# A change to a kernel

A Trainium2 kernel in raw Bass. Each change is traced through the code before it is run; then its result is given, and at the end why.

## The inputs

From the reference program:

~~~python
kernel_name = 'mk_gps_d2_gnn_r8_18c931'
~~~

The reference program's inputs, by name, type and shape:

~~~text
x: float32 [6250, 256]
src: int32 [100000]
dst: int32 [100000]
edge_weight: float32 [100000]
L0_gnn_W_l: float32 [256, 256]
L0_gnn_b_l: float32 [256]
L0_gnn_W_r: float32 [256, 256]
L0_gnn_b_r: float32 [256]
L0_gnn_att: float32 [8, 32]
L0_gnn_bias: float32 [256]
L0_mix_Wq: float32 [256, 256]
L0_mix_bq: float32 [256]
L0_mix_Wk: float32 [256, 256]
L0_mix_bk: float32 [256]
L0_mix_Wv: float32 [256, 256]
L0_mix_bv: float32 [256]
L0_mix_Wfc: float32 [256, 256]
L0_mix_bfc: float32 [256]
L0_ffn_Wg: float32 [256, 8]
L0_ffn_bg: float32 [8]
L0_ffn_W1: float32 [8, 256, 512]
L0_ffn_b1: float32 [8, 512]
L0_ffn_W2: float32 [8, 512, 256]
L0_ffn_b2: float32 [8, 256]
L1_gnn_W1: float32 [256, 64]
L1_gnn_b1: float32 [64]
L1_gnn_W2: float32 [64, 256]
L1_gnn_b2: float32 [256]
L1_mix_w_qkv: float32 [256, 768]
L1_mix_b_qkv: float32 [768]
L1_mix_kln_g: float32 [32]
L1_mix_kln_b: float32 [32]
L1_mix_vln_g: float32 [32]
L1_mix_vln_b: float32 [32]
L1_mix_w1: float32 [256, 256]
L1_mix_b1: float32 [256]
L1_mix_w2: float32 [256, 256]
L1_mix_b2: float32 [256]
L1_ffn_gate_w: float32 [256, 8]
L1_ffn_gate_b: float32 [8]
L1_ffn_w1: float32 [8, 256, 1024]
L1_ffn_b1: float32 [8, 1024]
L1_ffn_w2: float32 [8, 1024, 256]
L1_ffn_b2: float32 [8, 256]
~~~

## The kernel

This version passes the check below. Parts that the changes do not touch are left out, as marked.

~~~python
from contextlib import ExitStack
import numpy as np
import concourse.bass as bass
from concourse import mybir
ALU = mybir.AluOpType
ACT = mybir.ActivationFunctionType
AX = mybir.AxisListType
F32 = mybir.dt.float32
BF16 = mybir.dt.bfloat16
I32 = mybir.dt.int32
U32 = mybir.dt.uint32
P = 128
N = 6250
D = 256
E = 100000
H = 8
HC = D // H
KC = D // P
NB = (N + P - 1) // P
LAST = N - (NB - 1) * P
NP = NB * P
NT = (E + P - 1) // P
EP = NT * P
GS = 8
# ... lines 25 to 45 left out
UN = 2 * P
# ... lines 47 to 53 left out
RW = 2 * D + 2
TW = D + 2
# ... lines 56 to 59 left out
        self.eng, self.sem, self.base, self.n, self.first = eng, sem, 0, 0, 0
# ... lines 61 to 63 left out
    def sync(self):
        self.eng.wait_ge(self.sem, self.base + self.n)
    def begin(self, per):
        self.first, self.per, self.n = self.base + self.n, per, 0
# ... lines 68 to 72 left out
def pipeline(eng, count, unroll, *stages):
# ... lines 74 to 79 left out
    first = -(-most // unroll) + 1
    last = min(n for _, _, n in stages) // unroll
    if last - first < 2:
        first = last = 0
# ... lines 84 to 100 left out
def edge_steps(nc, m, a):
    with ExitStack() as ctx:
        def sb(name, shape, dt=F32):
            return ctx.enter_context(nc.sbuf_tensor("es_" + name, shape, dt))
# ... lines 105 to 114 left out
        ones = sb("ones", [1, P])
# ... lines 116 to 140 left out
        bank = [ps(f"bank{i}") for i in range(4)]
# ... lines 142 to 385 left out
    def sb(name, shape):
        return ctx.enter_context(nc.sbuf_tensor("pn_" + name, shape, F32))
# ... lines 388 to 400 left out
def project_nodes(nc, m, a):
    with ExitStack() as ctx:
        def sb(name, shape, dt=F32):
            return ctx.enter_context(nc.sbuf_tensor("pn_" + name, shape, dt))
# ... lines 405 to 413 left out
        xt = sb("xt", [P, 2, D])
        xls = sb("xls", [P, 2, LW])
        bank = [ctx.enter_context(nc.psum_tensor(f"pn_bank{i}", [P, 512], F32)) for i in range(8)]
# ... lines 417 to 423 left out
        with nc.Block() as block:
# ... lines 425 to 509 left out
            def _(pe):
# ... lines 511 to 537 left out
                def gram(k, u, r):
                    rows = LAST if isinstance(k, int) and k == NB - 1 else P
                    first, final = isinstance(k, int) and k == 0, isinstance(k, int) and k == NB - 1
# ... lines 541 to 546 left out
def score_edges(nc, m, a):
    with ExitStack() as ctx:
        def sb(name, shape, dt=F32):
            return ctx.enter_context(nc.sbuf_tensor("se_" + name, shape, dt))
        def ps(name, shape, dt=F32):
# ... lines 552 to 556 left out
        dlb, place = sb("dlb", [P, 2, GS * P], BF16), sb("place", [P, 1])
# ... lines 558 to 570 left out
        with nc.Block() as block:
# ... lines 572 to 603 left out
            def _(dve):
# ... lines 605 to 633 left out
                def scores(q, n, i):
# ... lines 635 to 639 left out
                    ex = m.ex[:, bass.ds(g * GS * H, GS * H)].rearrange("p (k h) -> p k h", h=H)
# ... lines 641 to 682 left out
def normalise_edges(nc, m, a):
    with ExitStack() as ctx:
        def sb(name, shape, dt=F32):
            return ctx.enter_context(nc.sbuf_tensor("ne_" + name, shape, dt))
# ... lines 687 to 690 left out
        bank = [ctx.enter_context(nc.psum_tensor(f"ne_bank{i}", [P, 512], F32)) for i in range(4)]
# ... lines 692 to 706 left out
        with nc.Block() as block:
# ... lines 708 to 733 left out
            def _(sp):
# ... lines 735 to 742 left out
                slots = m.buf1_d.rearrange("(q p b) d -> q p b d", p=P, b=16)
# ... lines 744 to 912 left out
        def sb(name, shape, dt=F32):
            return ctx.enter_context(nc.sbuf_tensor("ae_" + name, shape, dt))
# ... lines 915 to 1011 left out
def expert_loads0(m, a):
    part = lambda c: slice(c * P, (c + 1) * P)
    first = [(m.w1_0[:, c, e * F0:(e + 1) * F0], a["L0_ffn_W1"][e, part(c), :]) for c in range(KC) for e in range(NE)]
    second = [(m.w2_0[c][:, e * D:(e + 1) * D], a["L0_ffn_W2"][e, part(c), :]) for c in range(F0 // P) for e in range(NE)]
    return first + second
def attend_and_route0(nc, m, a):
    with ExitStack() as ctx:
        def sb(name, shape, dt=F32):
            return ctx.enter_context(nc.sbuf_tensor("ar_" + name, shape, dt))
        G = 7
        NGR = NB // G
# ... lines 1023 to 1025 left out
        xt, disp = sb("xt", [P, 4, D]), sb("disp", [P, 2, G, TW])
        score, mask1, mask2, both, cand = (sb(n, [P, G, NE]) for n in ("score", "mask1", "mask2", "both", "cand"))
# ... lines 1028 to 1031 left out
        token, tri, blank = sb("token", [P, NB]), sb("tri", [P, P]), sb("blank", [P, TW])
# ... lines 1033 to 1039 left out
        bank = [ctx.enter_context(nc.psum_tensor(f"ar_bank{i}", [P, 512], F32)) for i in range(8)]
# ... lines 1041 to 1044 left out
        sent = [s["sent0"], s["sent1"]]
        def rows_of(k):
            return m.acc[:, k, 0:D]
        def gates(g):
            return bank[6][:, 64 * (g % 2):64 * (g % 2) + G * NE].rearrange("p (b e) -> p b e", e=NE)
        def ranks(g):
            return bank[7][:, 128 * (g % 2):128 * (g % 2) + G * NE]
        def totals(g):
            return bank[7][:, 128 * (g % 2) + 64:128 * (g % 2) + 64 + G * NE]
        with nc.Block(no_gpsimd_drain=True) as block:
# ... lines 1055 to 1079 left out
            def _(pool):
# ... lines 1081 to 1098 left out
                for g in range(NGR):
# ... lines 1100 to 1102 left out
                    for i in range(G):
                        k = G * g + i
                        for e in range(2):
                            nc.gpsimd.indirect_dma_start(m.buf0_d, bass.IndirectOffsetOnAxis(ap=m.slots[:, e, k:k + 1], axis=0),
                                                         disp[:, g % 2, i, :], None, bounds_check=m.buf0_d.shape[0] - 1,
                                                         oob_is_err=False).then_inc(sent[g % 2], 16)
# ... lines 1109 to 1111 left out
            def _(dve):
# ... lines 1113 to 1117 left out
                def finish(k):
                    dve.wait_ge(s["mixed"], k + 1)
                    V.tensor_tensor(rows_of(k), rows_of(k), bank[k % 3][:, 0:D], ALU.add).then_inc(s["res_ready"], 1)
                def stats(k):
                    dve.wait_ge(s["res_ready"], k + 1)
                    V.bn_stats(m.st[:, k, :], rows_of(k)).then_inc(s["stat"], 1)
                def variance(g):
                    part = slice(G * g, G * g + G)
# ... lines 1126 to 1137 left out
                def normalise(g):
                    part = slice(G * g, G * g + G)
                    dve.wait_ge(s["std"], g + 1)
                    c.did(V.reciprocal(m.rstd[:, part], m.tmp1[:, part]))
                    if g >= 2:
                        dve.wait_ge(sent[g % 2], 32 * G * (g // 2))
                    V.tensor_copy(disp[:, g % 2, :, TW - 2], token[:, part]).then_inc(s["t_ready"], 1)
# ... lines 1145 to 1161 left out
                def choose(g):
                    present = wide(valid[:, G * g:G * g + G])
                    dve.wait_ge(s["g_made"], G * (g + 1))
                    V.tensor_tensor(score[:, :, :], gates(g), bg[:, :].unsqueeze(1).to_broadcast([P, G, NE]), ALU.add).then_inc(s["g_back"], 1)
                    dve.wait_ge(s["g_back"], g + 1)
                    top_one(mask1)
                    V.tensor_scalar(disp[:, g % 2, :, TW - 1], least[:, :], float(NE), None, ALU.add).then_inc(s["f_ready"], 1)
                    c.sync()
                    c.did(V.scalar_tensor_tensor(score[:, :, :], mask1[:, :, :], MASKED, score[:, :, :], ALU.mult, ALU.add))
                    c.sync()
                    dve.wait_ge(s["f_ready"], g + 1)
                    top_one(mask2)
                    c.did(V.tensor_tensor(mask1[:, :, :], mask1[:, :, :], present, ALU.mult))
                    c.sync()
                    c.did(V.tensor_tensor(mask2[:, :, :], mask2[:, :, :], present, ALU.mult))
                    c.sync()
                    V.tensor_tensor(both[:, :, :], mask1[:, :, :], mask2[:, :, :], ALU.add).then_inc(s["counted"], 1)
                def place(g):
                    now = incl[:, g % 2, :, :]
                    flat = lambda t: t.rearrange("p e b -> p (e b)")
                    by_block = lambda t: t.rearrange("p (b e) -> p b e", e=NE)
                    slot = score
                    dve.wait_ge(s["totals"], g + 1)
                    c.did(V.tensor_copy(tot[:, :, :], totals(g).rearrange("p (b e) -> p e b", e=NE)))
                    c.sync()
                    c.did(V.tensor_tensor(tot[:, :, 0], tot[:, :, 0], start[:, :] if g == 0 else incl[:, (g - 1) % 2, :, G - 1], ALU.add))
                    c.sync()
                    c.did(V.tensor_tensor_scan(flat(now), flat(notfirst[:, :, :]), flat(tot[:, :, :]), 0.0, ALU.mult, ALU.add))
                    c.sync()
                    c.did(V.tensor_tensor(slot[:, :, :], now.rearrange("p e b -> p b e"), by_block(totals(g)), ALU.subtract))
                    c.sync()
                    c.did(V.tensor_tensor(slot[:, :, :], slot[:, :, :], by_block(ranks(g)), ALU.add))
                    c.sync()
                    for e, mask in enumerate((mask1, mask2)):
                        c.did(V.tensor_tensor(mask[:, :, :], mask[:, :, :], slot[:, :, :], ALU.mult))
                    c.sync()
                    for e, mask in enumerate((mask1, mask2)):
                        c.did(V.tensor_reduce(sf[:, e, :], mask[:, :, :], AX.X, ALU.add))
                    c.sync()
                    V.tensor_tensor(m.slots[:, :, G * g:G * g + G], sf[:, :, :],
                                    absent[:, G * g:G * g + G].unsqueeze(1).to_broadcast([P, 2, G]), ALU.add).then_inc(s["slots"], 1)
# ... lines 1203 to 1258 left out
            def _(act):
                nc.scalar.activation(m.tmp1[:, :], m.tmp0[:, :], ACT.Sqrt).then_inc(s["sqrt"], 1)
                loads = expert_loads0(m, a)
                def normal_turned(k):
# ... lines 1263 to 1265 left out
                    nc.scalar.copy(xt[:, k % 4, :], bank[4 + k % 2][:, 0:D]).then_inc(s["xt_ready"], 1)
                def load_experts(n0, n1):
                    for out, w in loads[n0:n1]:
                        act.dma_start(out, w).then_inc(s["experts"], 16)
# ... lines 1270 to 1277 left out
                act.dma_start(m.b1_0, a["L0_ffn_b1"].rearrange("e (f p) -> p (e f)", p=P), allow_slow_non_contiguous=True)\
                    .then_inc(s["experts"], 16)
                act.wait_ge(s["experts"], 16 * (len(loads) + 1))
            @block.tensor
            def _(pe):
                def mix(k):
# ... lines 1284 to 1289 left out
                    nc.tensor.matmul(bank[k % 3][:, 0:D], m.ident[:, :], xs[k % RX], start=False, stop=True).then_inc(s["mixed"], 1)
# ... lines 1291 to 1298 left out
                def gate(k):
                    g, i = k // G, k % G
                    pe.wait_ge(s["xt_ready"], k + 1)
                    if i == 0 and g >= 2:
                        pe.wait_ge(s["g_back"], g - 1)
# ... lines 1304 to 1310 left out
                for g in range(NGR + 1):
# ... lines 1312 to 1318 left out
                    if g >= 1:
                        gate(G * g - 1)
                        pe.wait_ge(s["counted"], g)
                        if g >= 3:
                            pe.wait_ge(s["slots"], g - 2)
                        flat = both[:, :, :].rearrange("p b e -> p (b e)")
                        nc.tensor.matmul(ranks(g - 1), tri[:, :], flat, start=True, stop=True)
                        nc.tensor.matmul(totals(g - 1), m.ones[:, :], flat, start=True, stop=True).then_inc(s["totals"], 1)
def experts0(nc, m, a):
    with ExitStack() as ctx:
        def sb(name, shape, dt=F32):
            return ctx.enter_context(nc.sbuf_tensor("e0_" + name, shape, dt))
        FC = F0 // P
        w1, b1, w2, b2 = m.w1_0, m.b1_0, m.w2_0, m.b2_0
        xs, xt = sb("xs", [P, 2, 2, TW]), sb("xt", [P, 2, KC, UN])
# ... lines 1334 to 1336 left out
        bank = [ctx.enter_context(nc.psum_tensor(f"e0_bank{i}", [P, 512], F32)) for i in range(8)]
# ... lines 1338 to 1343 left out
        with nc.Block(no_gpsimd_drain=True) as block:
# ... lines 1345 to 1384 left out
            def _(pool):
                for j in range(T0):
# ... lines 1387 to 1389 left out
                    for t in range(2):
                        nc.gpsimd.indirect_dma_start(m.y0_d, bass.IndirectOffsetOnAxis(ap=idx[:, j, t:t + 1], axis=0), y[:, j % 2, t, :],
                                                     None, bounds_check=2 * NP - 1, oob_is_err=False).then_inc(y_out[j % 2], 16)
# ... lines 1393 to 1395 left out
            def _(act):
                def evacuate(j, u, r):
# ... lines 1398 to 1400 left out
                    nc.scalar.copy(xt[:, u, :, :].rearrange("p c n -> p (c n)"), xt_ps[u][:, :]).then_inc(s["xt_ready"], 1)
# ... lines 1402 to 1447 left out
def combine_and_project(nc, m, a):
    with ExitStack() as ctx:
        def sb(name, shape, dt=F32):
            return ctx.enter_context(nc.sbuf_tensor("cp_" + name, shape, dt))
        G = 7
        NGR = NB // G
        y = sb("y", [P, 2, 2, G, D])
        w1 = sb("w1", [P, KC, MH])
        xn, xt = sb("xn", [P, G, D]), sb("xt", [P, G, D])
        bank = [ctx.enter_context(nc.psum_tensor(f"cp_bank{i}", [P, 512], F32)) for i in range(6)]
# ... lines 1458 to 1462 left out
        with nc.Block() as block:
            @block.sync
            def _(sp):
# ... lines 1466 to 1472 left out
                def store(g, u, r):
                    sp.wait_ge(s["xt_ready"], G * (g + 1))
                    sp.dma_start(m.xnt_d[bass.ds(g * G, G)].rearrange("b p d -> p b d"), xt[:, :, :]).then_inc(s["xt_stored"], 16)
                    sp.wait_ge(s["t_ready"], g + 1)
# ... lines 1477 to 1479 left out
                sp.wait_ge(s["xt_stored"], 16 * NGR)
                sp.wait_ge(s["stored"], 16 * NGR)
            @block.vector
            def _(dve):
# ... lines 1484 to 1519 left out
                def scale(g, u, r):
                    dve.wait_ge(s["h_made"], G * (g + 1))
                    V.tensor_tensor(m.table[:, bass.ds(g * G, G), :], bank[4 + u][:, 0:G * MH].rearrange("p (b n) -> p b n", n=MH),
                                    m.dinv[:, bass.ds(g * G, G)].unsqueeze(2).to_broadcast([P, G, MH]), ALU.mult).then_inc(s["t_ready"], 1)
                pipeline(dve, NGR, 2, (0, combine), (1, scale))
            @block.scalar
            def _(act):
                def finish(g, u, r):
                    act.wait_ge(s["var"], g + 1)
                    nc.scalar.activation(group(m.tmp1, g), group(m.tmp0, g), ACT.Sqrt).then_inc(s["std"], 1)
                    for i in range(G):
                        k = g * G + i
                        act.wait_ge(s["xt_made"], k + 1)
                        if at_least(g, 1):
                            act.wait_ge(s["h_made"], k - (G - 1))
                            if i == 0:
                                act.wait_ge(s["xt_stored"], 16 * g)
                        nc.scalar.copy(xt[:, i, :], bank[i % 4][:, 0:D]).then_inc(s["xt_ready"], 1)
                pipeline(act, NGR, 2, (0, finish))
            @block.tensor
            def _(pe):
# ... lines 1541 to 1548 left out
                def project(g, u, i):
                    k = g * G + i
                    pe.wait_ge(s["xt_ready"], k + 1)
                    if i == 0 and at_least(g, 2):
                        pe.wait_ge(s["t_ready"], g - 1)
# ... lines 1554 to 1565 left out
def convolve(nc, m, a, which):
    with ExitStack() as ctx:
        def sb(name, shape, dt=F32):
            return ctx.enter_context(nc.sbuf_tensor(f"v{which}_" + name, shape, dt))
# ... lines 1570 to 1572 left out
        xt = sb("xt", [P, D])
        bank = [ctx.enter_context(nc.psum_tensor(f"v{which}_bank{i}", [P, 512], F32)) for i in range(8)]
        s = {n: m.sem(f"v{which}_" + n) for n in "in0 in1 tiles_in oh_ready summed added started xt_in weights".split()}
# ... lines 1576 to 1600 left out
        with nc.Block() as block:
# ... lines 1602 to 1616 left out
            def _(sp):
# ... lines 1618 to 1647 left out
                def load(k, u, r):
                    if at_least(k, 1):
                        sp.wait_ge(mixed, k)
                    sp.dma_start(xt[:, :], block_rows(m.xnt_d, k)).then_inc(s["xt_in"], 16)
# ... lines 1652 to 1660 left out
            def _(dve):
# ... lines 1662 to 1727 left out
                def finish(k, u, r):
                    dve.wait_ge(s["xb_ready"], k + 1)
                    dve.wait_ge(s["out_made"], k + 1)
                    V.tensor_tensor(xb[:, :], xb[:, :], bank[3][:, 0:D], ALU.add).then_inc(s["mixed"], 1)
                    dve.wait_ge(s["mixed"], k + 1)
                    res = of_block(m.acc, k)[:, 0:D]
                    V.tensor_tensor(res, res, xb[:, :], ALU.add).then_inc(s["res_ready"], 1)
                def refresh():
                    dve.wait_ge(s["added"], NS)
                    part = lambda t, c: t[:, 7 * c:7 * c + 7, :]
                    dinv = lambda c: m.dinv[:, 7 * c:7 * c + 7].unsqueeze(2).to_broadcast([P, 7, MH])
                    n = NB // 7
                    for c in range(n + 2):
                        if c < n:
                            V.tensor_tensor(part(m.agg, c), part(m.agg, c), dinv(c), ALU.mult).then_inc(s["scaled"], 1)
                        if 0 <= c - 1 < n:
                            dve.wait_ge(s["scaled"], c)
                            V.tensor_tensor(part(m.agg, c - 1), part(m.agg, c - 1), b1row[:, :].unsqueeze(1).to_broadcast([P, 7, MH]),
                                            ALU.add).then_inc(s["biased"], 1)
                        if 0 <= c - 2:
                            dve.wait_ge(s["biased"], c - 1)
                            V.scalar_tensor_tensor(part(m.table, c - 2), part(m.agg, c - 2), 0.0, dinv(c - 2),
# ... lines 1750 to 1778 left out
                else:
                    fold()
                    dve.wait_ge(s["weights"], 32)
                    pipeline(dve, NR, 1, conv[0], conv[1], (1, normalise, NB), conv[2], conv[3], (1, finish, NB))
            @block.scalar
            def _(act):
# ... lines 1785 to 1794 left out
                def gelu(k, u, r):
# ... lines 1796 to 1798 left out
                    for q in range(KC):
                        last = nc.scalar.activation(ht[:, q, :], bank[2][:, q * P:(q + 1) * P], ACT.Gelu, bias=m.c2[:, q:q + 1])
                    last.then_inc(s["ht_ready"], 1)
                if which == 0:
                    pipeline(act, NB, 1, (1, root), (0, square))
                    act.wait_ge(s["kv_used"], NB)
                    for q in range(KC):
                        nc.scalar.copy(m.gram[:, q, 0:P + 1], bank[4 + q][:, 0:P + 1]).then_inc(s["sums_out"], 1)
                        nc.scalar.copy(m.gram[:, q, P + 1:2 * P + 1], bank[6 + q][:, 0:P]).then_inc(s["sums_out"], 1)
# ... lines 1808 to 1812 left out
            def _(pe):
# ... lines 1814 to 1824 left out
                def project(k, u, r):
# ... lines 1826 to 1828 left out
                    for q in range(KC):
                        last = nc.tensor.matmul(bank[2][:, :], xt[:, q * P:(q + 1) * P],
                                                wkv[:, q, :, :, :].rearrange("p t h d -> p (t h d)"), start=(q == 0), stop=(q == KC - 1))
                    last.then_inc(s["kv_made"], 1)
                def sum_kv(k, u, r):
                    rows_ = LAST if isinstance(k, int) and k == NB - 1 else P
                    first, final = isinstance(k, int) and k == 0, isinstance(k, int) and k == NB - 1
                    pe.wait_ge(s["kn_ready"], 2 * k + 2)
                    for q in range(KC):
                        nc.tensor.matmul(bank[4 + q][:, 0:P + 1], vn[0:rows_, q * P:(q + 1) * P], kn[0:rows_, q, :],
                                         start=first, stop=final)
                        last = nc.tensor.matmul(bank[6 + q][:, 0:P], m.ones[0:rows_, :], kn[0:rows_, q, 0:P],
                                                start=first, stop=final)
                    last.then_inc(s["kv_used"], 1)
                def up(k, u, r):
# ... lines 1844 to 1846 left out
                    for j in range(KC):
                        for q in range(KC):
                            last = nc.tensor.matmul(bank[2][:, j * P:(j + 1) * P], m.m2[:, q, j * P:(j + 1) * P],
                                                    xt[:, q * P:(q + 1) * P], start=(q == 0), stop=(q == KC - 1))
# ... lines 1851 to 1878 left out
                    pe.wait_ge(s["weights"], 32)
                    pipeline(pe, NR, 1, even, (1, down, NB), (0, up, NB), odd)
def finish_and_route1(nc, m, a):
    with ExitStack() as ctx:
# ... lines 1883 to 1893 stand in the diff
        notfirst, start, limit = sb("notfirst", [P, NE, G]), sb("start", [P, NE]), sb("limit", [P, NE])
        valid, absent = sb("valid", [P, NB]), sb("absent", [P, NB])
        token, tri = sb("token", [P, NB]), sb("tri", [P, P])
# ... lines 1897 to 1904 stand in the diff
            return bank[6][:, 64 * (g % 2):64 * (g % 2) + G * NE].rearrange("p (b e) -> p b e", e=NE)
        def ranks(g):
            return bank[7][:, 128 * (g % 2):128 * (g % 2) + G * NE]
        def totals(g):
            return bank[7][:, 128 * (g % 2) + 64:128 * (g % 2) + 64 + G * NE]
        with nc.Block(no_gpsimd_drain=True) as block:
            @block.sync
            def _(sp):
                for g in range(NGR):
                    b0, b1 = G * g, min(G * g + G, NB - 1)
                    sp.wait_ge(s["res_ready"], G * (g + 1))
                    sp.dma_start(m.out[b0 * P:b1 * P, :].rearrange("(b p) d -> p b d", p=P), m.acc[:, b0:b1, 0:D]).then_inc(s["res_out"], 16)
                sp.dma_start(m.out[(NB - 1) * P:N, :], m.acc[0:LAST, NB - 1, 0:D]).then_inc(s["res_out"], 16)
                sp.wait_ge(s["res_out"], 16 * (NGR + 1))
            @block.gpsimd
            def _(pool):
                nc.gpsimd.memset(tri[:, :], 1.0).then_inc(s["masks"], 1)
# ... lines 1922 to 1925 left out
                nc.gpsimd.iota(token[:, :], [[P, NB]], base=0, channel_multiplier=1,
# ... lines 1927 to 1932 left out
                nc.gpsimd.affine_select(out=tri[:, :], in_=tri[:, :], compare_op=ALU.is_ge, fill=0.0, base=-1,
# ... lines 1934 to 1938 left out
                for g in range(NGR):
                    pool.wait_ge(s["r_ready"], G * (g + 1))
                    pool.wait_ge(s["xn_ready"], G * (g + 1))
                    pool.wait_ge(s["t_ready"], g + 1)
                    pool.wait_ge(s["p_ready"], g + 1)
                    pool.wait_ge(s["slots"], g + 1)
# ... lines 1945 to 1954 stand in the diff
                V = nc.vector
                V.memset(us[:, :, :, MH:P], 0.0).then_inc(s["ones"], 1)
                dve.wait_ge(s["ones"], 1)
                V.memset(us[:, :, :, MH], 1.0).then_inc(s["ones"], 1)
                def scale(g):
                    part = slice(G * g, G * g + G)
                    if g >= 2:
                        dve.wait_ge(s["ut_made"], G * (g - 1))
                    V.tensor_tensor(us[:, g % 2, :, 0:MH], m.agg[:, part, :], m.dinv[:, part].unsqueeze(2).to_broadcast([P, G, MH]),
                                    ALU.mult).then_inc(s["u_ready"], 1)
                def finish(k):
                    dve.wait_ge(s["made"], k + 1)
                    V.scalar_tensor_tensor(rows_of(k), bank[2 + k % 2][:, 0:D], 0.0, rows_of(k), ALU.max, ALU.add).then_inc(s["res_ready"], 1)
                def stats(k):
                    dve.wait_ge(s["res_ready"], k + 1)
                    V.bn_stats(m.st[:, k, :], rows_of(k)).then_inc(s["stat"], 1)
                def variance(g):
                    part = slice(G * g, G * g + G)
                    st, mean, tmp0, tmp1 = m.st[:, part, :], m.mean[:, part], m.tmp0[:, part], m.tmp1[:, part]
# ... lines 1974 to 1981 left out
                    c.did(V.scalar_tensor_tensor(tmp0, tmp0, D / 4.0, tmp1, ALU.mult, ALU.add))
                    c.sync()
                    V.tensor_scalar(tmp0, tmp0, 1.0 / D, EPS, ALU.mult, ALU.add).then_inc(s["var"], 1)
                def normalise(g):
# ... lines 1986 to 1994 stand in the diff
                    part = slice(G * g, G * g + G)
                    wide = lambda t: t[:, :].unsqueeze(2).to_broadcast([P, G, NE])
# ... lines 1997 to 2013 stand in the diff
                def place(g):
                    part = slice(G * g, G * g + G)
                    now = incl[:, g % 2, :, :]
                    flat = lambda t: t.rearrange("p e b -> p (e b)")
# ... lines 2018 to 2066 stand in the diff
                loads = [(w1_[:, e, c, :], a["L1_ffn_w1"][e, c * P:(c + 1) * P, :]) for e in range(2) for c in range(KC)]
                loads += [(w2_[:, e, f, :], a["L1_ffn_w2"][e, f * P:(f + 1) * P, :]) for e in range(2) for f in range(F1 // P)]
                def turned(k):
                    act.wait_ge(s["ut_made"], k + 1)
                    if k >= 4:
                        act.wait_ge(s["made"], k - 3)
                    nc.scalar.copy(ut[:, k % 4, :], bank[k % 2][:, 0:P]).then_inc(s["ut_ready"], 1)
                def normal_turned(k):
                    act.wait_ge(s["xt_made"], k + 1)
                    if k >= 4:
                        act.wait_ge(s["g_made"], k - 3)
# ... lines 2078 to 2113 stand in the diff
            def _(pe):
                def turn(k):
                    pe.wait_ge(s["u_ready"], k // G + 1)
                    if k >= 2:
                        pe.wait_ge(s["ut_ready"], k - 1)
                    nc.tensor.matmul(bank[k % 2][:, 0:P], us[:, k // G % 2, k % G, :], m.ident[:, :], start=True, stop=True).then_inc(s["ut_made"], 1)
# ... lines 2120 to 2123 left out
                    nc.tensor.matmul(bank[2 + k % 2][:, 0:D], ut[:, k % 4, :], w2[:, :], start=True, stop=True).then_inc(s["made"], 1)
                def turn_normal(k):
                    pe.wait_ge(s["xn_ready"], k + 1)
                    if k >= 2:
# ... lines 2128 to 2140 stand in the diff
                    last.then_inc(s["g_made"], 1)
                pe.wait_ge(s["ones"], 2)
# ... lines 2143 to 2166 stand in the diff
            m.big0[:, at + 2 * W:at + 4 * W].rearrange("p (u f d) -> p u f d", u=2, d=D))
def load_expert_weights1(eng, m, a, u, e, loaded):
    w1, w2 = weights1(m)
    eng.dma_start(w1[:, u, :, :], a["L1_ffn_w1"][bass.ds(e, 1)].rearrange("a (c p) f -> p (a c) f", p=P)).then_inc(loaded, 16)
    eng.dma_start(w2[:, u, :, :], a["L1_ffn_w2"][bass.ds(e, 1)].rearrange("a (f p) d -> p (a f) d", p=P)).then_inc(loaded, 16)
def experts1(nc, m, a):
    with ExitStack() as ctx:
        def sb(name, shape, dt=F32):
            return ctx.enter_context(nc.sbuf_tensor("e1_" + name, shape, dt))
        FC, UT = F1 // P, CT // 2
        UR = UT * P
# ... lines 2178 to 2182 left out
        room = [m.ex[:, i * UT * RW:(i + 1) * UT * RW] for i in range(3)] + [m.big0[:, 0:UT * RW]]
        xs, xt = [one.rearrange("p (t d) -> p t d", d=RW) for one in room], sb("xt", [P, KC, UR])
# ... lines 2185 to 2187 left out
        bank = [ctx.enter_context(nc.psum_tensor(f"e1_bank{i}", [P, 512], F32)) for i in range(8)]
        xt_ps, h_ps, y_ps = bank[0:2], bank[2:5], bank[5:8]
        s = {n: m.sem("e1_" + n) for n in ("biases w0 w1 x0 x1 x2 x3 y0 y1 xt_made xt_ready h_made h_ready down "
                                           "y_made y_ready indexed finished issued chain").split()}
        w_in, y_out = [s["w0"], s["w1"]], [s["y0"], s["y1"]]
        x_in = [s[f"x{u}"] for u in range(4)]
        with nc.Block(no_gpsimd_drain=True) as block:
            @block.sync
            def _(sp):
# ... lines 2197 to 2200 left out
                def load(j, v, r):
                    if at_least(j, 4):
                        sp.wait_ge(s["finished"], j - 3)
                    sp.dma_start(xs[v], m.buf1_d[bass.ds(j * UR, UR), :].rearrange("(t p) d -> p t d", p=P)).then_inc(x_in[v], 16)
# ... lines 2205 to 2210 left out
            def _(pool):
                def scatter(j, v, r):
# ... lines 2213 to 2217 left out
                    for t in range(UT):
                        nc.gpsimd.indirect_dma_start(m.out, bass.IndirectOffsetOnAxis(ap=idx[:, u, t:t + 1], axis=0),
                                                     y[:, u, t, :], None, bounds_check=N - 1, oob_is_err=False).then_inc(y_out[u], 16)
# ... lines 2221 to 2224 left out
            def _(dve):
                V = nc.vector
                def turned(j, v, r):
# ... lines 2228 to 2234 left out
                    for q in range(KC):
                        V.tensor_copy(xt[:, q, :], xt_ps[q][:, :]).then_inc(s["xt_ready"], 1)
                def finish(j, v, r):
                    e, u = 2 * r + v // 2, v % 2
                    if at_least(j, 2):
                        dve.wait_ge(y_out[u], 16 * UT * (2 * r + v // 2))
                    for t in range(UT):
                        dve.wait_ge(s["y_made"], UT * j + t + 1)
                        V.tensor_tensor(y[:, u, t, :], y_ps[(UT * v + t) % 2][:, 0:D], of_block(b2, e), ALU.add).then_inc(s["y_ready"], 1)
                    V.tensor_copy(idx[:, u, :], xs[v][:, :, RW - 1]).then_inc(s["indexed"], 1)
                    dve.wait_ge(s["y_ready"], UT * (j + 1))
                    c.at(j)
                    yu = y[:, u, :, :]
                    c.did(V.tensor_tensor(yu, yu, xs[v][:, :, 2 * D].unsqueeze(2).to_broadcast([P, UT, D]), ALU.mult))
                    c.sync()
                    c.did(V.tensor_tensor(bad[:, 0], yu, yu, ALU.not_equal))
                    c.did(V.tensor_scalar(bad[:, 1], yu, FMAX, None, ALU.is_gt))
                    c.did(V.tensor_scalar(bad[:, 2], yu, -FMAX, None, ALU.is_lt))
                    for i in range(3):
                        c.sync()
                        dve.sem_inc(s["issued"], 1)
                        c.did(V.copy_predicated(yu, bad[:, i], consts[:, i:i + 1].unsqueeze(2).to_broadcast([P, UT, D])))
                    c.sync()
                    V.tensor_tensor(yu, xs[v][:, :, D:2 * D], yu, ALU.add).then_inc(s["finished"], 1)
# ... lines 2259 to 2264 left out
                pipeline(dve, NU, 4, (0, turned), (1, finish))
            @block.scalar
            def _(act):
                def relu(j, v, r):
# ... lines 2269 to 2271 left out
                    for f in range(FC):
                        act.wait_ge(s["h_made"], FC * j + f + 1)
                        nc.scalar.activation(ht[:, f, 0:used[v % 2]], h_ps[f % 2][:, 0:used[v % 2]], ACT.Relu,
                                             bias=b1e[:, v // 2, f:f + 1]).then_inc(s["h_ready"], 1)
                pipeline(act, NU, 4, (0, relu))
            @block.tensor
            def _(pe):
                def turn(j, v, r):
# ... lines 2280 to 2282 left out
                    for q in range(KC):
                        for t in range(UT):
                            last = nc.tensor.transpose(xt_ps[q][:, t * P:(t + 1) * P], xs[v][:, t, q * P:(q + 1) * P], m.ident[:, :])
                    last.then_inc(s["xt_made"], 1)
                def up(j, v, r):
# ... lines 2288 to 2291 left out
                    for f in range(FC):
                        if f >= 2 or at_least(j, 1):
                            pe.wait_ge(s["h_ready"], FC * j + f - 1)
                        for q in range(KC):
                            last = nc.tensor.matmul(h_ps[f % 2][:, 0:n], w1[:, u, q, f * P:(f + 1) * P], xt[:, q, 0:n],
                                                    start=(q == 0), stop=(q == KC - 1))
                        last.then_inc(s["h_made"], 1)
                def down(j, v, r):
# ... lines 2300 to 2308 left out
                    nc.tensor.transpose(xt_ps[0][0:1, 0:P], m.ident[:, 0:1], m.ident[:, :]).then_inc(s["down"], 1)
                pipeline(pe, NU, 4, (1, up), (0, turn), (1, down))
def memory(nc, ctx):
    m = Chip()
    def sb(name, shape, dt=F32):
        return ctx.enter_context(nc.sbuf_tensor(name, shape, dt))
    def dram(name, shape, dt=F32):
# ... lines 2316 to 2325 left out
    m.ident, m.iota, m.ones = sb("ident", [P, P]), sb("iota", [P, P]), sb("ones", [P, P])
# ... lines 2327 to 2337 left out
    m.buf1_d = dram("buf1_d", [NE * CT * P, RW])
    m.dinv, m.prob, m.st, m.e8 = sb("dinv", [P, NB]), sb("prob", [P, NB]), sb("st", [P, NB, 6]), sb("e8", [P, NE])
    m.slots, m.erow, m.etab = sb("slots", [P, 2, NB], U32), sb("erow", [P, T0]), sb("etab", [1, T0], I32)
    m.rrow, m.rtab = sb("rrow", [1, T0]), sb("rtab", [1, T0], I32)
    m.xj_d = dram("xj_d", [2 * NG, P, GS // 2 * LW])
    m.ex = sb("ex", [P, NS * H])
# ... lines 2344 to 2405 left out
~~~

## The check

Each version is built for the chip and then run in the instruction-level simulator with its race detector on. The run must end, and the outputs must be finite and agree with the reference within bounds. A version can fail by a data race, a semaphore race, a deadlock, NaN or inf, wrong values, a read of memory that it has not written, or a refusal by the build. The simulator fills memory that was never written with NaN and refuses most reads of bytes that still belong to an earlier tile. The race detector takes semaphore waits and drains, with what follows from them, as order. Queue order serves between TensorE's matmuls and transposes, except in the row-tile case below; on another engine it does not order a compute instruction's write after an earlier compute instruction's read, whatever the distance. It also counts as data races, when nothing orders them, two engines on one PSUM bank and 32-partition quadrant, reads included; two matmuls from different row tiles of one tiling mode into one bank and quadrant; and two Pool instructions in which different Q7 cores both read or both write the same 16 partitions, the cores being counted from each operand's start partition. A wait on an engine's compute instruction covers its earlier compute instructions. Most reads of SBUF or PSUM bytes last written under another tensor's name are refused, padding included.

## Change 1, to the kernel above

~~~diff
--- before.py
+++ after.py
@@ -1883,11 +1883,13 @@
         def sb(name, shape, dt=F32):
             return ctx.enter_context(nc.sbuf_tensor("fr_" + name, shape, dt))
         G = 7
-        NGR = NB // G
+        NGR, DG, CHOSEN = NB // G, 3, 3
         w2, wg, bg = m.last_w2, m.last_wg, m.last_bg
         ut, us = sb("ut", [P, 4, P]), sb("us", [P, 2, G, P])
         shift = sb("shift", [P, NB])
-        xt, disp = sb("xt", [P, 4, D]), sb("disp", [P, 2, G, RW])
+        xt, pair = sb("xt", [P, 4, D]), sb("disp", [P, 2, G, RW])
+        third = m.ex[:, 0:G * RW].rearrange("p (g d) -> p g d", d=RW)
+        disp = [pair[:, 0], pair[:, 1], third]
         score, mask, cand, gap = (sb(n, [P, G, NE]) for n in ("score", "mask", "cand", "gap"))
         best, least, sf = sb("best", [P, G]), sb("least", [P, G]), sb("sf", [P, G])
         tot, incl = sb("tot", [P, NE, G]), sb("incl", [P, 2, NE, G])
@@ -1897,8 +1899,8 @@
         bank = [ctx.enter_context(nc.psum_tensor(f"fr_bank{i}", [P, 512], F32)) for i in range(8)]
         s = {n: m.sem("fr_" + n) for n in ("masks ones u_ready ut_made ut_ready made res_ready stat chain var std xn_ready "
                                            "xt_made xt_ready g_made g_back l_in exped counted totals t_ready p_ready r_ready slots shifted "
-                                           "sent0 sent1 experts res_out").split()}
-        sent = [s["sent0"], s["sent1"]]
+                                           "sent0 sent1 sent2 experts res_out").split()}
+        sent = [s["sent0"], s["sent1"], s["sent2"]]
         def rows_of(k):
             return m.acc[:, k, 0:D]
         def gates(g):
@@ -1945,10 +1947,10 @@
                     for i in range(G):
                         k = G * g + i
                         nc.gpsimd.indirect_dma_start(m.buf1_d, bass.IndirectOffsetOnAxis(ap=m.slots[:, 0, k:k + 1], axis=0),
-                                                     disp[:, g % 2, i, :], None, bounds_check=m.buf1_d.shape[0] - 1,
-                                                     oob_is_err=False).then_inc(sent[g % 2], 16)
-                for u in range(2):
-                    pool.wait_ge(sent[u], 16 * G * ((NGR + 1 - u) // 2))
+                                                     disp[g % DG][:, i, :], None, bounds_check=m.buf1_d.shape[0] - 1,
+                                                     oob_is_err=False).then_inc(sent[g % DG], 16)
+                for u in range(DG):
+                    pool.wait_ge(sent[u], 16 * G * ((NGR + DG - 1 - u) // DG))
             @block.vector
             def _(dve):
                 c = Chain(dve, s["chain"])
@@ -1986,9 +1988,9 @@
                     part = slice(G * g, G * g + G)
                     dve.wait_ge(s["std"], g + 1)
                     c.did(V.reciprocal(m.rstd[:, part], m.tmp1[:, part]))
-                    if g >= 2:
-                        dve.wait_ge(sent[g % 2], 16 * G * (g // 2))
-                    V.tensor_copy(disp[:, g % 2, :, RW - 1], token[:, part]).then_inc(s["t_ready"], 1)
+                    if g >= DG:
+                        dve.wait_ge(sent[g % DG], 16 * G * (g // DG))
+                    V.tensor_copy(disp[g % DG][:, :, RW - 1], token[:, part]).then_inc(s["t_ready"], 1)
                     c.sync()
                     V.scalar_tensor_tensor(shift[:, part], m.mean[:, part], -1.0, m.rstd[:, part], ALU.mult, ALU.mult).then_inc(s["shifted"], 1)
                 def choose(g):
@@ -1997,17 +1999,23 @@
                     e8 = m.e8[:, :].unsqueeze(1).to_broadcast([P, G, NE])
                     dve.wait_ge(s["g_made"], G * (g + 1))
                     V.tensor_tensor(score[:, :, :], gates(g), bg[:, :].unsqueeze(1).to_broadcast([P, G, NE]), ALU.add).then_inc(s["g_back"], 1)
+                    yield
                     dve.wait_ge(s["g_back"], g + 1)
                     c.did(V.tensor_reduce(best[:, :], score[:, :, :], AX.X, ALU.max))
+                    yield
                     c.sync()
                     c.did(V.tensor_tensor(cand[:, :, :], score[:, :, :], wide(best), ALU.is_equal))
                     V.tensor_tensor(gap[:, :, :], score[:, :, :], wide(best), ALU.subtract).then_inc(s["l_in"], 1)
+                    yield
                     c.sync()
                     c.did(V.tensor_tensor(cand[:, :, :], cand[:, :, :], e8, ALU.mult))
+                    yield
                     c.sync()
                     c.did(V.tensor_reduce(least[:, :], cand[:, :, :], AX.X, ALU.min))
+                    yield
                     c.sync()
                     c.did(V.tensor_tensor(mask[:, :, :], e8, wide(least), ALU.is_equal))
+                    yield
                     c.sync()
                     V.tensor_tensor(mask[:, :, :], mask[:, :, :], valid[:, part].unsqueeze(2).to_broadcast([P, G, NE]), ALU.mult)\
                         .then_inc(s["counted"], 1)
@@ -2018,49 +2026,64 @@
                     over, slot = score, cand
                     dve.wait_ge(s["totals"], g + 1)
                     c.did(V.tensor_copy(tot[:, :, :], totals(g).rearrange("p (b e) -> p e b", e=NE)))
+                    yield
                     c.sync()
                     c.did(V.tensor_tensor(tot[:, :, 0], tot[:, :, 0], start[:, :] if g == 0 else incl[:, (g - 1) % 2, :, G - 1], ALU.add))
+                    yield
                     c.sync()
                     c.did(V.tensor_tensor_scan(flat(now), flat(notfirst[:, :, :]), flat(tot[:, :, :]), 0.0, ALU.mult, ALU.add))
+                    yield
                     c.sync()
                     c.did(V.tensor_tensor(slot[:, :, :], now.rearrange("p e b -> p b e"), totals(g).rearrange("p (b e) -> p b e", e=NE), ALU.subtract))
+                    yield
                     c.sync()
                     c.did(V.tensor_tensor(slot[:, :, :], slot[:, :, :], ranks(g).rearrange("p (b e) -> p b e", e=NE), ALU.add))
+                    yield
                     c.sync()
                     c.did(V.tensor_tensor(over[:, :, :], slot[:, :, :], limit[:, :].unsqueeze(1).to_broadcast([P, G, NE]), ALU.is_ge))
+                    yield
                     c.sync()
                     c.did(V.scalar_tensor_tensor(slot[:, :, :], over[:, :, :], 1.0e6, slot[:, :, :], ALU.mult, ALU.add))
+                    yield
                     c.sync()
                     c.did(V.tensor_tensor(slot[:, :, :], mask[:, :, :], slot[:, :, :], ALU.mult))
+                    yield
                     c.sync()
                     c.did(V.tensor_reduce(sf[:, :], slot[:, :, :], AX.X, ALU.add))
                     dve.wait_ge(s["exped"], g + 1)
                     c.did(V.tensor_reduce(best[:, :], gap[:, :, :], AX.X, ALU.add))
+                    yield
                     c.sync()
                     c.did(V.reciprocal(m.prob[:, part], best[:, :]))
                     V.tensor_tensor(m.slots[:, 0, part], sf[:, :], absent[:, part], ALU.add).then_inc(s["slots"], 1)
-                    c.sync()
-                    V.tensor_copy(disp[:, g % 2, :, RW - 2], m.prob[:, part]).then_inc(s["p_ready"], 1)
+                    yield
+                    c.sync()
+                    V.tensor_copy(disp[g % DG][:, :, RW - 2], m.prob[:, part]).then_inc(s["p_ready"], 1)
                 scale(0)
                 scale(1)
                 dve.wait_ge(s["masks"], 10)
                 c.did(V.tensor_scalar(absent[:, :], valid[:, :], -1.0, -1.0e6, ALU.add, ALU.mult))
-                for g in range(NGR + 1):
+                for g in range(NGR + 2):
+                    first = choose(g - 2) if g >= 2 else iter(())
+                    second = place(g - 2) if g >= 2 else iter(())
+                    for i in range(G):
+                        if g < NGR:
+                            finish(G * g + i)
+                            if i > 0:
+                                stats(G * g + i - 1)
+                        for _ in range(3 if i < CHOSEN else 4):
+                            next(first if i < CHOSEN else second, None)
+                        if i == CHOSEN - 1:
+                            for _ in first:
+                                pass
+                    for _ in second:
+                        pass
                     if g < NGR:
-                        for k in range(G * g, G * g + G):
-                            finish(k)
-                            if k > G * g:
-                                stats(k - 1)
                         stats(G * g + G - 1)
                         variance(g)
                         if g + 2 < NGR:
                             scale(g + 2)
-                    if g >= 1:
-                        choose(g - 1)
-                    if g < NGR:
                         normalise(g)
-                    if g >= 1:
-                        place(g - 1)
             @block.scalar
             def _(act):
                 w1_, w2_ = weights1(m)
@@ -2078,36 +2101,35 @@
                     nc.scalar.copy(xt[:, k % 4, :], bank[4 + k % 2][:, 0:D]).then_inc(s["xt_ready"], 1)
                 def normal(g):
                     act.wait_ge(s["shifted"], g + 1)
-                    if g >= 2:
-                        act.wait_ge(sent[g % 2], 16 * G * (g // 2))
+                    if g >= DG:
+                        act.wait_ge(sent[g % DG], 16 * G * (g // DG))
                     for i in range(G):
                         k = G * g + i
-                        nc.scalar.activation(disp[:, g % 2, i, 0:D], rows_of(k), ACT.Identity, bias=shift[:, k:k + 1],
+                        nc.scalar.activation(disp[g % DG][:, i, 0:D], rows_of(k), ACT.Identity, bias=shift[:, k:k + 1],
                                              scale=m.rstd[:, k:k + 1]).then_inc(s["xn_ready"], 1)
                 def residual(k):
                     g = k // G
-                    if g >= 2 and k % G == 0:
-                        act.wait_ge(sent[g % 2], 16 * G * (g // 2))
+                    if g >= DG and k % G == 0:
+                        act.wait_ge(sent[g % DG], 16 * G * (g // DG))
                     act.wait_ge(s["res_ready"], k + 1)
-                    nc.scalar.copy(disp[:, g % 2, k % G, D:2 * D], rows_of(k)).then_inc(s["r_ready"], 1)
+                    nc.scalar.copy(disp[g % DG][:, k % G, D:2 * D], rows_of(k)).then_inc(s["r_ready"], 1)
                 for k in range(4):
                     turned(k)
-                for g in range(NGR + 1):
+                for g in range(NGR + 2):
                     for k in range(G * g, G * g + G):
                         if k + 4 < NB:
                             turned(k + 4)
-                        if g >= 1:
+                        if 1 <= g <= NGR:
                             normal_turned(k - G)
                             residual(k - G)
                             for out, w in loads[k - G:k - G + 1]:
                                 act.dma_start(out, w).then_inc(s["experts"], 16)
+                        if g >= 2 and k % G == CHOSEN - 1:
+                            act.wait_ge(s["l_in"], g - 1)
+                            nc.scalar.activation(gap[:, :, :], gap[:, :, :], ACT.Exp).then_inc(s["exped"], 1)
                     if g < NGR:
                         act.wait_ge(s["var"], g + 1)
                         nc.scalar.activation(m.tmp1[:, G * g:G * g + G], m.tmp0[:, G * g:G * g + G], ACT.Sqrt).then_inc(s["std"], 1)
-                    if g >= 1:
-                        act.wait_ge(s["l_in"], g)
-                        nc.scalar.activation(gap[:, :, :], gap[:, :, :], ACT.Exp).then_inc(s["exped"], 1)
-                    if g < NGR:
                         normal(g)
                 act.wait_ge(s["experts"], 16 * len(loads))
             @block.tensor
@@ -2128,13 +2150,13 @@
                         pe.wait_ge(s["xt_ready"], k - 1)
                     for q in range(KC):
                         last = nc.tensor.transpose(bank[4 + k % 2][:, q * P:(q + 1) * P],
-                                                   disp[:, k // G % 2, k % G, q * P:(q + 1) * P], m.ident[:, :])
+                                                   disp[k // G % DG][:, k % G, q * P:(q + 1) * P], m.ident[:, :])
                     last.then_inc(s["xt_made"], 1)
                 def gate(k):
                     g, i = k // G, k % G
                     pe.wait_ge(s["xt_ready"], k + 1)
-                    if i == 0 and g >= 2:
-                        pe.wait_ge(s["g_back"], g - 1)
+                    if i == 0 and g >= 1:
+                        pe.wait_ge(s["g_back"], g)
                     for q in range(KC):
                         last = nc.tensor.matmul(gates(g)[:, i, :], xt[:, k % 4, q * P:(q + 1) * P], wg[:, q, :],
                                                 start=(q == 0), stop=(q == KC - 1))
@@ -2143,24 +2165,27 @@
                 for k in range(4):
                     turn(k)
                 project(0)
-                for g in range(NGR + 1):
+                def rank(g):
+                    pe.wait_ge(s["counted"], g + 1)
+                    if g >= 2:
+                        pe.wait_ge(s["slots"], g - 1)
+                    flat = mask[:, :, :].rearrange("p b e -> p (b e)")
+                    nc.tensor.matmul(ranks(g), tri[:, :], flat, start=True, stop=True)
+                    nc.tensor.matmul(totals(g), m.ones[:, :], flat, start=True, stop=True).then_inc(s["totals"], 1)
+                for g in range(NGR + 2):
                     for k in range(G * g, G * g + G):
                         if k + 4 < NB:
                             turn(k + 4)
                         if k + 1 < NB:
                             project(k + 1)
-                        if g >= 1:
+                        if 1 <= g <= NGR:
                             turn_normal(k - G)
                             if k > G * g:
                                 gate(k - G - 1)
-                    if g >= 1:
+                        if g >= 2 and k % G == CHOSEN - 1:
+                            rank(g - 2)
+                    if 1 <= g <= NGR:
                         gate(G * g - 1)
-                        pe.wait_ge(s["counted"], g)
-                        if g >= 3:
-                            pe.wait_ge(s["slots"], g - 2)
-                        flat = mask[:, :, :].rearrange("p b e -> p (b e)")
-                        nc.tensor.matmul(ranks(g - 1), tri[:, :], flat, start=True, stop=True)
-                        nc.tensor.matmul(totals(g - 1), m.ones[:, :], flat, start=True, stop=True).then_inc(s["totals"], 1)
 def weights1(m):
     W, at = KC * F1, NB * MH
     return (m.big0[:, at:at + 2 * W].rearrange("p (u c f) -> p u c f", u=2, c=KC),
~~~

### Trace

1. Hunks in order.
- `NGR, DG, CHOSEN = NB // G, 3, 3`; `disp` becomes a list: two slots of the tensor "disp" and `third`, a view of `m.ex`.
- Semaphore `sent2` is added and `sent` has three entries.
- Pool: scatter source and semaphore go by `g % DG`; the final waits cover three slots.
- DVE `normalise`: slot wait and token write go by `DG`.
- DVE `choose` and `place` become generators with yields.
- DVE main loop runs `NGR + 2` trips; `choose(g-2)` and `place(g-2)` are interleaved with `finish`/`stats`.
- ACT: `normal` and `residual` use `DG`; Exp on `gap` moves to `k % G == 2`; trips become `NGR + 2`.
- PE: `turn_normal` reads the new slots; `gate` waits on `g_back >= g` from g = 1; `rank(g-2)` moves to `k % G == 2`.

2. Constants. N = 6250 gives NB = 49, LAST = 106, NGR = 7. RW = 514, so a slot holds 7·514 = 3598 floats. `m.ex` is `[P, NS * H]`. NS is on a left-out line, but `score_edges` slices `g * GS * H, GS * H` over groups covering NT = 782 tiles, which points to at least 6256 columns. So `0:3598` looks in range. The "disp" tensor keeps its old shape and SBUF use does not grow.

3. Are bytes of `third` read unwritten or under another name? The scatter reads all 514 columns: `0:D` from `normal`, `D:2 * D` from `residual`, 512 from `place`, 513 from `normalise`. Every write goes through `m.ex`, and PE and the DMA read through it too. Later `experts1` refills `m.ex` by DMA, after the Block ends. The printed lines here put expert weights in `m.big0`, not `m.ex`. Where `last_w2`, `last_wg` and `last_bg` live is left out. Closed by the four column writes as far as is printed.

4. Slot reuse. Group 3 reuses slot 0: `normalise(3)` and `normal(3)` wait `sent[0] >= 112`, which is the seven scatters of group 0 at 16 each. Group 6 waits 224; group 5 waits `sent[2] >= 112`. Can a later increment help meet such a wait? Group 3's scatters need `t_ready`, `xn_ready`, `r_ready`, `p_ready` and `slots` of group 3, each after its engine's slot wait, so no. DVE's column 512 write in `place(3)` follows DVE's own wait in `normalise(3)`. The Trainium skill says only the full count of a DMA's increments means its data has landed, and every wait asks for a full count. Final waits: u = 0 gives 9//3 = 3 groups (0, 3, 6), u = 1 gives 8//3 = 2, u = 2 gives 7//3 = 2. These match.

5. PE's read of slot columns `0:D` against `normal(g+3)`: ACT passed `xt_made` for all of group g in trip g+1, before trip g+3. Closed by `act.wait_ge(s["xt_made"], k + 1)`.

6. Generator counts. `choose` has 6 yields, so 7 segments: i = 0 runs segments 1-3 (`g_back`, `best`, `l_in`), i = 1 runs 4-6, i = 2 runs 7 (`counted`). `place` has 10 yields, so 11 segments: 4 at i = 3, 4 at i = 4, 3 at i = 5. Both are exhausted before `variance`, so chain users stay in sequence; `finish` and `stats` do not touch the chain.

7. Deadlock, middle trip g = 3. DVE `finish(21)` needs `project(21)`, issued by PE at k = 20. `choose(1)` needs `g_made >= 14`; `gate(13)` is the last item of PE trip 2. PE at k = 21 does `turn(25)`, `project(22)`, `turn_normal(14)`. At k = 22 it does `project(23)`, then `gate(14)`, which waits `g_back >= 2`: `choose(1)` segment 1, run at DVE i = 0 after `finish(21)`. No cycle. `rank(1)` at k = 23 comes after `project(24)` and waits `counted >= 2`, met at DVE i = 2 after `finish(23)`. DVE i = 3 needs `project(24)`, already issued before the rank, then `totals >= 2`.

8. ACT in trip 3: at k = 23, after `turned(27)`, `normal_turned(16)`, `residual(16)`, it waits `l_in >= 2`, raised at DVE i = 0. `place(1)` segment 9 waits `exped >= 2` at i = 5. Could ACT stick before k = 23? `residual(14)` belongs to group 2 and needs no slot wait. In trip 4, `residual(21)` waits group 0's scatters, which need `place(0)`, in DVE trip 2. `normal(3)` at the end of trip 3 waits the same scatters. `normal_turned(16)` needs `g_made >= 13`, met in PE trip 2. `scale(5)` needs `ut_made >= 28`; `turn(27)` is issued at k = 23. The order is acyclic.

9. First and last trips. g = 0: no gate, no `choose`. g = 1: `gate(0)` waits nothing on `g_back`. g = 2: `choose(0)`, and `rank(0)` without a `slots` wait. g = 7: DVE has no `finish`; PE runs `turn_normal(42..48)`, `gate(42)` after `g_back >= 6` from `choose(5)`, `rank(5)`, `gate(48)`. g = 8: `choose(6)` has `g_made` 49; ACT's Exp comes at k = 58 and waits `l_in >= 7`; `rank(6)` waits `counted >= 7`. All seven groups are handled.

10. PSUM bank 6: can gates of group g+1 be written while `choose(g)` reads the other half of the bank? The skill's PSUM page says a collision goes by bank and quadrant whatever the columns. `gate(7(g+1))` waits `g_back >= g + 1`, signalled by the read itself. Without the strengthened wait this would overlap; with it, it closes.

11. PSUM bank 7: `rank(g)` writes it while `place(g-1)` could read it. `rank(g)` waits `counted >= g + 1`, raised by `choose(g)`, issued on DVE after the whole of `place(g-1)`; a wait on a compute instruction covers its engine's earlier compute instructions. Reads of `place(g)` follow `totals`. Ordered.

12. Shared scratch. `mask`: `choose(g)` rewrites it after `place(g-1)`, which waited on `totals`, so PE's reads are done. `gap`: rewritten after DVE waited `exped`. `best`: `place` rewrites it after `exped`, which follows the `l_in` subtract that reads it; the next `choose` rewrites it after the sync on the reciprocal. `score`/`over`, `cand`/`slot` and `tot` are followed by chain syncs before rewriting. `sf`: the `slots` add reads it outside the chain, but later chain waits in `choose(g+1)` cover that earlier instruction. Nothing open.

13. `score` written in segment 1 is covered against `place(g-1)` by chain syncs; the last reader of `over` (segment 7) was synced at segment 8. Closed.

14. Resources. One semaphore more; how `m.sem` allocates is left out, against 256 in hardware. Operands: DVE, ACT, PE and the DMA all take `third` in SBUF with partitions from dim 0, so they are legal.

15. Weighing. No fault is found in order, counts or banks. The riskiest new access is the use of `m.ex` as the third slot, closed by the full-column writes and by `sent[g % DG]`; next is bank 6, closed by `pe.wait_ge(s["g_back"], g)`. What remains open is unseen allocation: NS, the `last_*` tensors and the semaphore pool. The forecast is a pass.

Verdict before the run: it passes the check (chance of passing: 87 in 100).

### Result

The version passed the check. It also gave the right result on a Trainium2 chip.

## Why change 1 passed

A near version failed with a data race:

~~~text
PsumBankConflict: PSUM bank conflict (core 0): PE WRITE(fr_bank6) and the earlier DVE READ(fr_bank6) both use PSUM bank 6, partitions 0-31, and nothing orders them: the earlier instruction is DVE instruction #5331 and engine PE is only synchronized with DVE instructions through #5330.
Prior Instruction I-24659 : DVE TensorTensor wait:S[fr_g_made]>=7 out=[dt.float32@fr_score_set:[[56, 128], [1, 56]]] in=[dt.float32@fr_bank6_set:[[512, 128], [1, 56]], dt.float32@last_bg_set:[[8, 128], [0, 7], [1, 8]]] op=AluOpType.add  update:S[fr_g_back]++1
[cut]
~~~

From that version to this one:

~~~diff
--- before.py
+++ after.py
@@ -2156,6 +2156,6 @@
                     g, i = k // G, k % G
                     pe.wait_ge(s["xt_ready"], k + 1)
-                    if i == 0 and g >= 2:
-                        pe.wait_ge(s["g_back"], g - 1)
+                    if i == 0 and g >= 1:
+                        pe.wait_ge(s["g_back"], g)
                     for q in range(KC):
                         last = nc.tensor.matmul(gates(g)[:, i, :], xt[:, k % 4, q * P:(q + 1) * P], wg[:, q, :],
~~~

The place most easily broken is PSUM bank 6. `gates(g)` alternates between two ranges of 56 columns in it, from 0 and from 64, so `gate` for group g+1 writes the bank where DVE's first instruction of `choose(g)` reads.

In the kernel before the change, `rank`'s work closed each PE trip from g = 1 on. Its `pe.wait_ge(s["counted"], g)` came after `choose(g - 1)` had read bank 6 and before the next group's first gate. The change moves that wait: in trip 2, `gate(7)` is issued at k = 15 and `rank(0)` only at k = 16.

What holds the order now is `if i == 0 and g >= 1:` with `pe.wait_ge(s["g_back"], g)`. `gate(7)` waits for `g_back` 1, which the read itself raises.

The near version kept `g >= 2` and `g - 1`, so group 1 had no wait. The message names that read: `wait:S[fr_g_made]>=7`, `update:S[fr_g_back]++1`, DVE #5331, with PE synchronized only through #5330. The PE instruction is not printed; likely it is `gate(7)`'s first matmul.

The deciding rule goes by bank and quadrant: the message names bank 6 and partitions 0-31, and the Trainium skill's PSUM page reports such pairs raising a collision on trn2 even at disjoint columns. The near version on a chip: not run.

The trace in hindsight. The forecast was right. Step 10 decided it: it asked whether gates of group g+1 could be written "while `choose(g)` reads the other half of the bank" and closed that with the strengthened `g_back` wait, the lines by which the near version differs. It did not name the old `counted` wait that had protected bank 6.

Recounted: 7 segments in `choose`, 11 in `place`, slot waits 112 and 224, final waits for 3, 2 and 2 groups, Exp at k = 58.

Steps 2, 3 and 14 rested partly on left-out lines: NS, the homes of the `last_` tensors and the semaphore pool. The passing run and the right result on the chip settle those doubts for this version.

To carry over. When a wait is moved later in an engine's stream, list every buffer it also protected by position, and check that each access to a shared PSUM bank and quadrant now issued before it still comes behind a wait that covers the other engine's read, even where the columns are disjoint.
